# A change to a kernel

A Trainium2 kernel in raw Bass. Each change is traced through the code before it is run; then its result is given, and at the end why.

## The inputs

From the reference program:

~~~python
kernel_name = 'mk_dlrm_tower_d1_rec_r8_aa4b4a'
~~~

The reference program's inputs, by name, type and shape:

~~~text
dense_ctx: float32 [1024, 16]
ids: int32 [1024, 32]
tbl_0: float32 [12500, 32]
tbl_1: float32 [1000, 32]
tbl_2: float32 [125000, 32]
tbl_3: float32 [1250, 32]
tbl_4: float32 [125000, 32]
tbl_5: float32 [1250, 32]
tbl_6: float32 [1000, 32]
tbl_7: float32 [1250, 32]
tbl_8: float32 [1000, 32]
tbl_9: float32 [125000, 32]
tbl_10: float32 [125000, 32]
tbl_11: float32 [125000, 32]
tbl_12: float32 [1000, 32]
tbl_13: float32 [12500, 32]
tbl_14: float32 [1250, 32]
tbl_15: float32 [12500, 32]
tbl_16: float32 [125000, 32]
tbl_17: float32 [12500, 32]
tbl_18: float32 [12500, 32]
tbl_19: float32 [12500, 32]
tbl_20: float32 [12500, 32]
tbl_21: float32 [1000, 32]
tbl_22: float32 [12500, 32]
tbl_23: float32 [1000, 32]
tbl_24: float32 [12500, 32]
tbl_25: float32 [1250, 32]
tbl_26: float32 [12500, 32]
tbl_27: float32 [1000, 32]
tbl_28: float32 [1250, 32]
tbl_29: float32 [1250, 32]
tbl_30: float32 [1250, 32]
tbl_31: float32 [1250, 32]
W_top1: float32 [272, 512]
b_top1: float32 [512]
W_top2: float32 [512, 256]
b_top2: float32 [256]
W_top3: float32 [256, 1]
L0_rec_filter_0: float32 [1, 1024, 128]
L0_rec_filter_1: float32 [1, 4096, 128]
~~~

## The kernel

This version passes the check below.

~~~python
from contextlib import ExitStack
from typing import NamedTuple
import numpy as np
import concourse.bass as bass
from concourse import mybir
P = 128
F32 = mybir.dt.float32
F32R = mybir.dt.float32r
I32 = mybir.dt.int32
U32 = mybir.dt.uint32
ALU = mybir.AluOpType
ACT = mybir.ActivationFunctionType
AX = mybir.AxisListType.X
FIELDS = 32
DIM = 32
BATCH = 1024
UNITS = 128
DENSE = 16
HID1, HID2 = 512, 256
BTILES = BATCH // P
QD = 4
QUADS = DIM // QD
ITERS = BTILES * QUADS
LAST_SHIFT = FIELDS // 2
SHIFTS = P // FIELDS
CHUNKS = LAST_SHIFT // SHIFTS + 1
LAST_ROWS = FIELDS // 2
ROUNDS = CHUNKS + 2
GROUP = 4
STEPS = QD * FIELDS // GROUP
BANKS = STEPS // 2
TILE_BANKS = BANKS // QD
MACS = BANKS * GROUP
SLOTS = 8
POOL_OPS = 6
MLP_PE, MLP_ACT = 4, 9
class Quad(NamedTuple):
    n: object
    bt: object
    q: object
    prepares: bool
    mixes: bool
    sums: bool
    opens: bool
    closes: bool
def quads(engine):
    yield Quad(0, 0, 0, True, False, False, True, False)
    yield Quad(1, 0, 1, True, True, False, False, False)
    with engine.Fori(2, QUADS) as q:
        yield Quad(q, 0, q, True, True, True, False, False)
    with engine.Fori(1, BTILES) as bt:
        yield Quad(bt * QUADS, bt, 0, True, True, True, True, False)
        yield Quad(bt * QUADS + 1, bt, 1, True, True, True, False, True)
        with engine.Fori(2, QUADS) as q:
            yield Quad(bt * QUADS + q, bt, q, True, True, True, False, False)
    yield Quad(ITERS, BTILES, 0, False, True, True, True, False)
    yield Quad(ITERS + 1, BTILES, 1, False, False, True, False, True)
def wait(engine, semaphore, count):
    if isinstance(count, int) and count <= 0:
        return
    engine.wait_ge(semaphore, count)
def selection_matrices():
    s, m = np.divmod(np.arange(P), FIELDS)
    takes = [m] + [m + SHIFTS * t + s for t in range(CHUNKS)]
    ones = np.arange(FIELDS)[:, None, None] == np.stack(takes)[None] % FIELDS
    return np.ascontiguousarray(np.concatenate([ones, ones]).astype(np.float32))
def build_program(nc, dense, ids, tables, w1t, b1t, w2t, b2t, w3t, filter0, filter1, selection, out):
    ctx = ExitStack()
    with ctx:
        def sb(name, shape, dt=F32):
            return ctx.enter_context(nc.sbuf_tensor(name, shape, dt))
        def ps(name):
            return ctx.enter_context(nc.psum_tensor(name, [P, 512], F32))
        def sem(name):
            return ctx.enter_context(nc.semaphore(name))
        ids_sb = sb("ids_sb", [P, BTILES, FIELDS], I32)
        idx_now = sb("idx_now", [P, FIELDS], I32)
        e_land = sb("e_land", [P, FIELDS, DIM])
        e_cur = sb("e_cur", [P, DIM, FIELDS])
        e_quad = sb("e_quad", [P, QD, SHIFTS, FIELDS])
        parts = sb("parts", [2 * FIELDS, 512], F32R)
        select_raw = sb("select_raw", [2 * FIELDS, CHUNKS + 1, P])
        select = sb("select", [2 * FIELDS, CHUNKS + 1, P], F32R)
        x0 = sb("x0", [P, QD, FIELDS])
        ident = sb("ident", [P, P])
        fold_a = sb("fold_a", [P, CHUNKS, UNITS])
        fold_b = sb("fold_b", [P, CHUNKS, UNITS])
        w0 = sb("w0", [P, CHUNKS, UNITS])
        base_t = sb("base_t", [P, 512])
        pairs = sb("pairs", [P, 2, 512])
        cur1 = sb("cur1", [P, 512])
        cur1_hi = sb("cur1_hi", [P, 512], F32R)
        cur1_lo = sb("cur1_lo", [P, 512], F32R)
        w1_raw = sb("w1_raw", [P, FIELDS * UNITS])
        w1_hi = sb("w1_hi", [P, FIELDS * UNITS], F32R)
        w1_lo = sb("w1_lo", [P, FIELDS * UNITS], F32R)
        mac = sb("mac", [P, 2, 2, UNITS])
        prod = sb("prod", [P, SLOTS, GROUP * UNITS])
        sum_a = sb("sum_a", [P, GROUP * UNITS])
        sum_b = sb("sum_b", [P, GROUP * UNITS])
        sum_c = sb("sum_c", [P, 2 * UNITS])
        sum_d = sb("sum_d", [P, 2 * UNITS])
        cur2 = sb("cur2", [P, QD, UNITS])
        acc1 = sb("acc1", [P, QD, P])
        acc2 = sb("acc2", [P, QD, UNITS])
        sum1 = sb("sum1", [P, P])
        sum2 = sb("sum2", [P, UNITS])
        dense_sb = sb("dense_sb", [P, BTILES, DENSE])
        dense_now = sb("dense_now", [P, DENSE])
        in2_t = sb("in2_t", [P, P])
        in3_t = sb("in3_t", [DENSE, P])
        top1 = sb("top1", [P, 2, HID1])
        top1_d = sb("top1_d", [DENSE, HID1])
        top2 = sb("top2", [P, HID1 // P, HID2])
        top3 = sb("top3", [P, HID2 // P])
        bias1 = sb("bias1", [P, HID1 // P])
        bias2 = sb("bias2", [P, HID2 // P])
        h1_t = sb("h1_t", [P, HID1 // P, P])
        h2_t = sb("h2_t", [P, HID2 // P, P])
        y_sb = sb("y_sb", [1, BATCH])
        mix = [ps(f"mix{i}") for i in range(4)]
        trans = [ps(f"trans{i}") for i in range(2)]
        cur1_ps = ps("cur1_ps")
        mlp_ps = ps("mlp_ps")
        ids_loaded = sem("ids_loaded")
        idx_ready = sem("idx_ready")
        gathered = sem("gathered")
        land_copied = sem("land_copied")
        fold_loaded = sem("fold_loaded")
        fold_zeroed = sem("fold_zeroed")
        select_loaded = sem("select_loaded")
        select_ready = sem("select_ready")
        w0_ready = sem("w0_ready")
        w1_loaded = [sem(f"w1_loaded{i}") for i in range(4)]
        w1_hi_ready = sem("w1_hi_ready")
        w1_lo_ready = sem("w1_lo_ready")
        mlp_loaded = sem("mlp_loaded")
        dense_loaded = sem("dense_loaded")
        ident_steps = sem("ident_steps")
        quad_staged = sem("quad_staged")
        x0_staged = sem("x0_staged")
        transposed = sem("transposed")
        parts_high = sem("parts_high")
        parts_ready = sem("parts_ready")
        base_ready = sem("base_ready")
        pairs_ready = sem("pairs_ready")
        layer1_done = sem("layer1_done")
        cur1_ready = sem("cur1_ready")
        hi_ready = sem("hi_ready")
        lo_ready = sem("lo_ready")
        mix_done = sem("mix_done")
        macs_done = sem("macs_done")
        prods_done = sem("prods_done")
        pool_done = sem("pool_done")
        acc1_added = sem("acc1_added")
        acc1_closed = sem("acc1_closed")
        acc1_zeroed = sem("acc1_zeroed")
        acc2_added = sem("acc2_added")
        acc2_closed = sem("acc2_closed")
        acc2_zeroed = sem("acc2_zeroed")
        dense_ready = sem("dense_ready")
        mlp_pe = sem("mlp_pe")
        mlp_act = sem("mlp_act")
        stored = sem("stored")
        block = ctx.enter_context(nc.Block())
        w1_view = filter1[0].rearrange("(h m) n -> m h n", m=UNITS)
        w0_view = filter0[0]
        W1_PART = FIELDS * UNITS // 4
        def fold_loads():
            for shift in range(LAST_SHIFT + 1):
                t, s = divmod(shift, SHIFTS)
                count = FIELDS if shift < LAST_SHIFT else LAST_ROWS
                for m0, m1, turn in ((0, min(count, FIELDS - shift), 0), (FIELDS - shift, count, FIELDS)):
                    if m0 >= m1:
                        continue
                    a0 = (m0 + shift - turn) * FIELDS + m0
                    b0 = m0 * FIELDS + m0 + shift - turn
                    span = (m1 - m0 - 1) * (FIELDS + 1) + 1
                    rows = slice(FIELDS * s + m0, FIELDS * s + m1)
                    yield fold_a[rows, t, :], w0_view[a0:a0 + span:FIELDS + 1, :]
                    if shift:
                        yield fold_b[rows, t, :], w0_view[b0:b0 + span:FIELDS + 1, :]
        N_FOLD = len(list(fold_loads()))
        @block.sync
        def _(sp):
            sp.dma_start(ids_sb[:], ids.rearrange("(t p) f -> p t f", p=P)).then_inc(ids_loaded, 16)
            sp.dma_start(select_raw[:], selection).then_inc(select_loaded, 16)
            for dst, src in fold_loads():
                sp.dma_start(dst, src).then_inc(fold_loaded, 16)
            sp.dma_start(dense_sb[:], dense.rearrange("(t p) c -> p t c", p=P)).then_inc(dense_loaded, 16)
            sp.dma_start(top1[:], w1t[0:2 * P, :].rearrange("(k p) n -> p k n", p=P)).then_inc(mlp_loaded, 16)
            sp.dma_start(top1_d[:], w1t[2 * P:2 * P + DENSE, :]).then_inc(mlp_loaded, 16)
            sp.dma_start(top2[:], w2t.rearrange("(k p) n -> p k n", p=P)).then_inc(mlp_loaded, 16)
            with nc.allow_non_contiguous_dma(reason="a few hundred words"):
                sp.dma_start(top3[:], w3t.rearrange("(k p) o -> p (k o)", p=P)).then_inc(mlp_loaded, 16)
                sp.dma_start(bias1[:], b1t.rearrange("(k p) -> p k", p=P)).then_inc(mlp_loaded, 16)
                sp.dma_start(bias2[:], b2t.rearrange("(k p) -> p k", p=P)).then_inc(mlp_loaded, 16)
            sp.wait_ge(mlp_act, 1 + MLP_ACT * BTILES)
            sp.dma_start(out.rearrange("b o -> o b"), y_sb[:]).then_inc(stored, 16)
            sp.wait_ge(stored, 16)
        @block.gpsimd
        def _(pool):
            def set_indices(bt):
                nc.gpsimd.tensor_copy(idx_now[:], ids_sb[:, bt, :]).then_inc(idx_ready, 1)
                pool.wait_ge(idx_ready, bt + 1)
            def gather(f):
                nc.gpsimd.indirect_dma_start(
                    out=e_land[:, f, :], out_offset=None, in_=tables[f],
                    in_offset=bass.IndirectOffsetOnAxis(ap=idx_now[:, f:f + 1].bitcast(U32), axis=0),
                ).then_inc(gathered, 16)
            pool.wait_ge(ids_loaded, 16)
            set_indices(0)
            for f in range(FIELDS):
                gather(f)
            nc.gpsimd.memset(ident[:], 0.0).then_inc(ident_steps, 1)
            pool.wait_ge(ident_steps, 1)
            nc.gpsimd.affine_select(out=ident[:], in_=ident[:], compare_op=ALU.not_equal, fill=1.0,
                                    base=0, pattern=[[-1, P]], channel_multiplier=1).then_inc(ident_steps, 1)
            def add_products(quad, j):
                tile = (quad.n - 1) * QD + j
                ops = tile * POOL_OPS
                slot = [(j * TILE_BANKS + i) % SLOTS for i in range(TILE_BANKS)]
                wait(pool, pool_done, ops - POOL_OPS + 3)
                pool.wait_ge(prods_done, tile * 16 + 2 * GROUP)
                nc.gpsimd.tensor_tensor(sum_a[:], prod[:, slot[0], :], prod[:, slot[1], :],
                                        ALU.add).then_inc(pool_done, 1)
                pool.wait_ge(prods_done, tile * 16 + 4 * GROUP)
                nc.gpsimd.tensor_tensor(sum_b[:], prod[:, slot[2], :], prod[:, slot[3], :],
                                        ALU.add).then_inc(pool_done, 1)
                pool.wait_ge(pool_done, ops + 2)
                nc.gpsimd.tensor_tensor(sum_a[:], sum_a[:], sum_b[:], ALU.add).then_inc(pool_done, 1)
                pool.wait_ge(pool_done, ops + 3)
                nc.gpsimd.tensor_tensor(sum_c[:], sum_a[:, 0:2 * UNITS], sum_a[:, 2 * UNITS:],
                                        ALU.add).then_inc(pool_done, 1)
                pool.wait_ge(pool_done, ops + 4)
                pool.wait_ge(macs_done, (tile + 1) * 16)
                nc.gpsimd.tensor_tensor(sum_d[:], sum_c[:], mac[:, j % 2, :, :].rearrange("p a n -> p (a n)"),
                                        ALU.add).then_inc(pool_done, 1)
                pool.wait_ge(pool_done, ops + 5)
                if j == 0:
                    if not isinstance(quad.n, int) or quad.n > 1:
                        pool.wait_ge(acc2_added, quad.n)
                nc.gpsimd.tensor_tensor(cur2[:, j, :], sum_d[:, 0:UNITS], sum_d[:, UNITS:],
                                        ALU.add).then_inc(pool_done, 1)
            def mix_quad(quad, fields):
                for j in range(QD):
                    add_products(quad, j)
                    for f in fields[j::QD]:
                        gather(f)
            def mix_batch_tile(bt, gathers):
                for q in range(QUADS):
                    if gathers and q == 0:
                        pool.wait_ge(land_copied, bt + 1)
                        pool.wait_ge(gathered, 16 * FIELDS * (bt + 1))
                        set_indices(bt + 1)
                    fields = list(range(2 * q * QD, 2 * (q + 1) * QD)) if gathers and q < QUADS // 2 else []
                    mix_quad(Quad(bt * QUADS + q + 1, bt, q, True, True, True, False, False), fields)
            mix_batch_tile(0, True)
            with pool.Fori(1, BTILES - 1) as bt:
                mix_batch_tile(bt, True)
            mix_batch_tile(BTILES - 1, False)
        @block.scalar
        def _(act):
            for i in range(4):
                part = slice(i * W1_PART, (i + 1) * W1_PART)
                act.dma_start(w1_raw[:, part].rearrange("p (h n) -> p h n", n=UNITS),
                              w1_view[:, i * FIELDS // 4:(i + 1) * FIELDS // 4, :]).then_inc(w1_loaded[i], 16)
            act.wait_ge(select_loaded, 16)
            nc.scalar.activation(select[:], select_raw[:], ACT.Copy).then_inc(select_ready, 1)
            for i in range(4):
                part = slice(i * W1_PART, (i + 1) * W1_PART)
                act.wait_ge(w1_loaded[i], 16)
                nc.scalar.activation(w1_hi[:, part], w1_raw[:, part], ACT.Copy).then_inc(w1_hi_ready, 1)
            act.sem_inc(mlp_act, 1)
            act.wait_ge(mlp_loaded, 16 * 6)
            def multiply(quad, a):
                n = quad.n
                bank = (n - 1) * BANKS + a
                j = a // TILE_BANKS
                if a == 0 or a == BANKS // 2:
                    act.wait_ge(x0_staged, 2 * n - 1 if a == 0 else 2 * n)
                act.wait_ge(mix_done, (n - 1) * STEPS + 2 * a + 2)
                wait(act, pool_done, ((n - 1) * QD + j - 2) * POOL_OPS + (1 if a % TILE_BANKS < 2 else 2))
                for i in range(GROUP):
                    h = (a % TILE_BANKS) * 2 * GROUP + GROUP + i
                    nc.scalar.activation(prod[:, a % SLOTS, i * UNITS:(i + 1) * UNITS],
                                         mix[(2 * a + 1) % 4][:, i * UNITS:(i + 1) * UNITS], ACT.Copy,
                                         scale=x0[:, j, h:h + 1]).then_inc(prods_done, 1)
            def split_high(n, half):
                act.wait_ge(cur1_ready, n + 1)
                wait(act, mix_done, (n - 1) * STEPS + (half + 1) * STEPS // 2)
                cols = slice(half * 256, half * 256 + 256)
                nc.scalar.activation(cur1_hi[:, cols], cur1[:, cols], ACT.Copy).then_inc(hi_ready, 1)
            def round_fields(n):
                act.wait_ge(transposed, n * ROUNDS + 1)
                nc.scalar.activation(parts[:], trans[0][0:2 * FIELDS, :], ACT.Copy).then_inc(parts_high, 1)
            def copy_base(n):
                act.wait_ge(transposed, n * ROUNDS + 2)
                wait(act, pairs_ready, n * CHUNKS)
                nc.scalar.activation(base_t[:], trans[1][:], ACT.Copy).then_inc(base_ready, 1)
            def finish_layer1(n):
                act.wait_ge(layer1_done, (n + 1) * CHUNKS)
                wait(act, lo_ready, 2 * n)
                wait(act, acc1_added, n)
                wait(act, hi_ready, 2 * n)
                nc.scalar.activation(cur1[:], cur1_ps[:], ACT.Relu).then_inc(cur1_ready, 1)
                split_high(n, 0)
            def mlp_stage(bt, k):
                u = bt - 1
                act.wait_ge(mlp_pe, 1 + u * MLP_PE + k + 1)
                if k == 0:
                    nc.scalar.activation(in2_t[:], mlp_ps[:, 0:P], ACT.Copy).then_inc(mlp_act, 1)
                    nc.scalar.activation(in3_t[:], mlp_ps[0:DENSE, P:2 * P], ACT.Copy).then_inc(mlp_act, 1)
                elif k == 1:
                    for c in range(HID1 // P):
                        nc.scalar.activation(h1_t[:, c, :], mlp_ps[:, c * P:(c + 1) * P], ACT.Relu,
                                             bias=bias1[:, c:c + 1]).then_inc(mlp_act, 1)
                elif k == 2:
                    for c in range(HID2 // P):
                        nc.scalar.activation(h2_t[:, c, :], mlp_ps[:, c * P:(c + 1) * P], ACT.Relu,
                                             bias=bias2[:, c:c + 1]).then_inc(mlp_act, 1)
                else:
                    nc.scalar.activation(y_sb[0:1, bass.ds(u * P, P)], mlp_ps[0:1, 0:P],
                                         ACT.Copy).then_inc(mlp_act, 1)
            for quad in quads(act):
                n = quad.n
                if not quad.mixes:
                    if quad.prepares:
                        round_fields(n)
                        copy_base(n)
                        finish_layer1(n)
                    else:
                        for k in range(MLP_PE):
                            mlp_stage(quad.bt, k)
                    continue
                for a in range(BANKS):
                    multiply(quad, a)
                    if a == 1:
                        split_high(n - 1, 1)
                    if quad.prepares and a == 2:
                        round_fields(n)
                    if quad.prepares and a == 5:
                        copy_base(n)
                    if quad.prepares and a == 12:
                        finish_layer1(n)
                    if quad.closes and a in (8, 10, 12, 14):
                        mlp_stage(quad.bt, (a - 8) // 2)
        @block.vector
        def _(dve):
            nc.vector.memset(fold_b[0:FIELDS, 0, :], 0.0).then_inc(fold_zeroed, 1)
            nc.vector.memset(acc1[:], 0.0).then_inc(acc1_zeroed, 1)
            nc.vector.memset(acc2[:], 0.0).then_inc(acc2_zeroed, 1)
            dve.sem_inc(acc2_added, 1)
            dve.wait_ge(fold_loaded, 16 * N_FOLD)
            dve.wait_ge(fold_zeroed, 1)
            nc.vector.tensor_tensor(w0[:, 0:4, :], fold_a[:, 0:4, :], fold_b[:, 0:4, :],
                                    ALU.add).then_inc(w0_ready, 1)
            nc.vector.tensor_tensor(w0[0:LAST_ROWS, 4, :], fold_a[0:LAST_ROWS, 4, :], fold_b[0:LAST_ROWS, 4, :],
                                    ALU.add).then_inc(w0_ready, 1)
            for i in range(4):
                part = slice(i * W1_PART, (i + 1) * W1_PART)
                dve.wait_ge(w1_hi_ready, i + 1)
                nc.vector.tensor_tensor(w1_lo[:, part], w1_raw[:, part], w1_hi[:, part].bitcast(F32),
                                        ALU.subtract).then_inc(w1_lo_ready, 1)
            dve.wait_ge(dense_loaded, 16)
            def open_batch_tile(bt):
                dve.wait_ge(gathered, 16 * FIELDS * (bt + 1))
                wait(dve, quad_staged, bt * QUADS)
                nc.vector.tensor_copy(e_cur[:],
                                      e_land[:].rearrange("p f d -> p d f")).then_inc(land_copied, 1)
            def stage_quad(quad):
                n = quad.n
                dve.wait_ge(land_copied, quad.bt + 1)
                wait(dve, transposed, (n - 1) * ROUNDS + 1)
                wait(dve, x0_staged, 2 * n)
                now = e_cur[:, bass.ds(quad.q * QD, QD), :].unsqueeze(2)
                nc.vector.tensor_copy(e_quad[:], now.to_broadcast((P, QD, SHIFTS, FIELDS))).then_inc(quad_staged, 1)
            def split_fields(n):
                dve.wait_ge(parts_high, n + 1)
                low = slice(FIELDS, 2 * FIELDS)
                nc.vector.tensor_tensor(parts[low, :], trans[0][low, :], parts[low, :].bitcast(F32),
                                        ALU.subtract).then_inc(parts_ready, 1)
            def stage_x0(n, half):
                dve.wait_ge(quad_staged, n + 1)
                wait(dve, prods_done, (n - 1) * MACS + (half + 1) * MACS // 2)
                wait(dve, macs_done, (n - 1) * MACS + (half + 1) * MACS // 2)
                nc.vector.tensor_copy(x0[:, 2 * half:2 * half + 2, :],
                                      e_quad[:, 2 * half:2 * half + 2, 0, :]).then_inc(x0_staged, 1)
            def multiply_pairs(n, t):
                rows = P if t < CHUNKS - 1 else LAST_ROWS
                dve.wait_ge(transposed, n * ROUNDS + t + 3)
                if t == 0:
                    dve.wait_ge(base_ready, n + 1)
                wait(dve, layer1_done, n * CHUNKS + max(t - 1, 0))
                nc.vector.tensor_tensor(pairs[0:rows, t % 2, :], trans[t % 2][0:rows, :],
                                        base_t[0:rows, :], ALU.mult).then_inc(pairs_ready, 1)
            def split_low(n, half):
                dve.wait_ge(hi_ready, 2 * n + half + 1)
                wait(dve, mix_done, (n - 1) * STEPS + (half + 1) * STEPS // 2)
                cols = slice(half * 256, half * 256 + 256)
                nc.vector.tensor_tensor(cur1_lo[:, cols], cur1[:, cols], cur1_hi[:, cols].bitcast(F32),
                                        ALU.subtract).then_inc(lo_ready, 1)
            def add_acc1(n, bt):
                dve.wait_ge(cur1_ready, n + 1)
                dve.wait_ge(acc1_zeroed, bt + 1)
                wait(dve, acc1_added, n)
                flat = acc1[:].rearrange("p j b -> p (j b)")
                nc.vector.tensor_tensor(flat, flat, cur1[:], ALU.add).then_inc(acc1_added, 1)
            def close_acc1(bt):
                dve.wait_ge(acc1_added, bt * QUADS)
                dve.wait_ge(mlp_pe, 1 + MLP_PE * (bt - 1))
                nc.vector.tensor_reduce(sum1[:], acc1[:].rearrange("p j b -> p b j"), AX,
                                        ALU.add).then_inc(acc1_closed, 1)
                if not isinstance(bt, int):
                    dve.wait_ge(acc1_closed, bt)
                    nc.vector.memset(acc1[:], 0.0).then_inc(acc1_zeroed, 1)
            def add_acc2(quad):
                n = quad.n
                dve.wait_ge(pool_done, (n - 1) * QD * POOL_OPS)
                dve.wait_ge(acc2_zeroed, quad.bt if quad.opens or quad.closes else quad.bt + 1)
                dve.wait_ge(acc2_added, n - 1)
                nc.vector.scalar_tensor_tensor(acc2[:], cur2[:], 0.0, acc2[:], ALU.max,
                                               ALU.add).then_inc(acc2_added, 1)
            def close_acc2(n, bt):
                dve.wait_ge(acc2_added, n)
                dve.wait_ge(mlp_pe, 1 + MLP_PE * (bt - 1))
                nc.vector.tensor_reduce(sum2[:], acc2[:].rearrange("p j n -> p n j"), AX,
                                        ALU.add).then_inc(acc2_closed, 1)
                nc.vector.tensor_copy(dense_now[:], dense_sb[:, bt - 1, :]).then_inc(dense_ready, 1)
                if not isinstance(bt, int):
                    dve.wait_ge(acc2_closed, bt)
                    nc.vector.memset(acc2[:], 0.0).then_inc(acc2_zeroed, 1)
            def multiply_add(n, e):
                j = e // TILE_BANKS
                if e == 0 or e == BANKS // 2:
                    dve.wait_ge(x0_staged, 2 * n - 1 if e == 0 else 2 * n)
                dve.wait_ge(mix_done, (n - 1) * STEPS + 2 * e + 1)
                if e % TILE_BANKS == 0:
                    wait(dve, pool_done, ((n - 1) * QD + j - 2) * POOL_OPS + 5)
                for i in range(GROUP):
                    k = (e % TILE_BANKS) * GROUP + i
                    h = (e % TILE_BANKS) * 2 * GROUP + i
                    src = mix[(2 * e) % 4][:, i * UNITS:(i + 1) * UNITS]
                    dst = mac[:, j % 2, i % 2, :]
                    scale = x0[:, j, h:h + 1]
                    if k < 2:
                        nc.vector.tensor_scalar(dst, src, scale, None, ALU.mult).then_inc(macs_done, 1)
                    else:
                        dve.wait_ge(macs_done, (n - 1) * MACS + e * GROUP + i - 1)
                        nc.vector.scalar_tensor_tensor(dst, src, scale, dst, ALU.mult,
                                                       ALU.add).then_inc(macs_done, 1)
            for quad in quads(dve):
                n = quad.n
                if not quad.mixes:
                    if quad.prepares:
                        open_batch_tile(0)
                        stage_quad(quad)
                        stage_x0(n, 0)
                        split_fields(n)
                        for t in range(CHUNKS):
                            multiply_pairs(n, t)
                        split_low(n, 0)
                        add_acc1(n, quad.bt)
                    else:
                        add_acc2(quad)
                        close_acc2(n, quad.bt)
                    continue
                for e in range(BANKS):
                    multiply_add(n, e)
                    if e == 0:
                        stage_x0(n - 1, 1)
                        if quad.opens:
                            if quad.prepares:
                                open_batch_tile(quad.bt)
                            close_acc1(quad.bt)
                        if quad.prepares:
                            stage_quad(quad)
                    if e == 2:
                        split_low(n - 1, 1)
                    if quad.sums and e == 5:
                        add_acc2(quad)
                        if quad.closes:
                            close_acc2(n, quad.bt)
                    if quad.prepares:
                        if e == 4:
                            split_fields(n)
                        if e in (6, 7, 8, 9, 10):
                            multiply_pairs(n, e - 6)
                        if e == 12:
                            stage_x0(n, 0)
                        if e == 14:
                            split_low(n, 0)
                        if e == 15:
                            add_acc1(n, quad.bt)
        @block.tensor
        def _(pe):
            def transpose_fields(n):
                pe.wait_ge(quad_staged, n + 1)
                wait(pe, pairs_ready, n * CHUNKS)
                for d in range(QD):
                    op = nc.tensor.transpose(trans[0][:, d * P:(d + 1) * P],
                                             e_quad[:, d, :, :].rearrange("p c f -> p (c f)"), ident[:])
                op.then_inc(transposed, 1)
            def place_fields(n, r):
                if r == 1:
                    pe.wait_ge(parts_ready, n + 1)
                    wait(pe, pairs_ready, n * CHUNKS - 1)
                elif r == 3:
                    pe.wait_ge(base_ready, n + 1)
                elif r > 3:
                    pe.wait_ge(pairs_ready, n * CHUNKS + r - 3)
                nc.tensor.matmul(trans[r % 2][:], select[:, r - 1, :], parts[:],
                                 start=True, stop=True).then_inc(transposed, 1)
            def layer1(n, t):
                rows = LAST_ROWS if t == CHUNKS - 1 else P
                pe.wait_ge(pairs_ready, n * CHUNKS + t + 1)
                if t == 0:
                    wait(pe, cur1_ready, n)
                nc.tensor.matmul(cur1_ps[:], w0[0:rows, t, :], pairs[0:rows, t % 2, :],
                                 start=(t == 0), stop=(t == CHUNKS - 1)).then_inc(layer1_done, 1)
            def layer2(n, s):
                j, k = divmod(s, STEPS // QD)
                if k == 0 and j % 2 == 0:
                    pe.wait_ge(lo_ready, 2 * n - 1 if j == 0 else 2 * n)
                bank = (n - 1) * BANKS + s // 2
                wait(pe, prods_done if s % 2 else macs_done, (bank - 1) * GROUP)
                hi, lo = cur1_hi[:, j * P:(j + 1) * P], cur1_lo[:, j * P:(j + 1) * P]
                cols = slice(k * GROUP * UNITS, (k + 1) * GROUP * UNITS)
                nc.tensor.matmul(mix[s % 4][:], hi, w1_hi[:, cols], start=True, stop=False)
                nc.tensor.matmul(mix[s % 4][:], hi, w1_lo[:, cols], start=False, stop=False)
                nc.tensor.matmul(mix[s % 4][:], lo, w1_hi[:, cols], start=False, stop=True).then_inc(mix_done, 1)
            def mlp_stage(bt, k):
                u = bt - 1
                if k == 0:
                    pe.wait_ge(acc2_closed, bt)
                    pe.wait_ge(dense_ready, bt)
                    pe.wait_ge(mlp_act, 1 + u * MLP_ACT)
                    nc.tensor.transpose(mlp_ps[:, 0:P], sum2[:], ident[:])
                    nc.tensor.transpose(mlp_ps[0:DENSE, P:2 * P], dense_now[:], ident[:]).then_inc(mlp_pe, 1)
                elif k == 1:
                    pe.wait_ge(acc1_closed, bt)
                    pe.wait_ge(mlp_act, 1 + u * MLP_ACT + 2)
                    for c in range(HID1 // P):
                        cols = slice(c * P, (c + 1) * P)
                        nc.tensor.matmul(mlp_ps[:, cols], top1[:, 0, cols], sum1[:], start=True, stop=False)
                        nc.tensor.matmul(mlp_ps[:, cols], top1[:, 1, cols], in2_t[:], start=False, stop=False)
                        op = nc.tensor.matmul(mlp_ps[:, cols], top1_d[:, cols], in3_t[:], start=False, stop=True)
                    op.then_inc(mlp_pe, 1)
                elif k == 2:
                    pe.wait_ge(mlp_act, 1 + u * MLP_ACT + 6)
                    for c in range(HID2 // P):
                        cols = slice(c * P, (c + 1) * P)
                        for i in range(HID1 // P):
                            op = nc.tensor.matmul(mlp_ps[:, cols], top2[:, i, cols], h1_t[:, i, :],
                                                  start=(i == 0), stop=(i == HID1 // P - 1))
                    op.then_inc(mlp_pe, 1)
                else:
                    pe.wait_ge(mlp_act, 1 + u * MLP_ACT + 8)
                    for i in range(HID2 // P):
                        op = nc.tensor.matmul(mlp_ps[0:1, 0:P], top3[:, i:i + 1], h2_t[:, i, :],
                                              start=(i == 0), stop=(i == HID2 // P - 1))
                    op.then_inc(mlp_pe, 1)
            ROUND_AT = {5: 0, 10: 1, 11: 2, 14: 3, 17: 4, 19: 5, 21: 6}
            LAYER1_AT = {18: 0, 20: 1, 22: 2, 24: 3, 26: 4}
            MLP_AT = {17: 0, 20: 1, 24: 2, 28: 3}
            pe.sem_inc(mlp_pe, 1)
            pe.wait_ge(ident_steps, 2)
            for quad in quads(pe):
                n = quad.n
                if not quad.mixes:
                    if quad.prepares:
                        pe.wait_ge(w0_ready, 2)
                        transpose_fields(n)
                        pe.wait_ge(select_ready, 1)
                        for r in range(1, ROUNDS):
                            place_fields(n, r)
                            if r >= 3:
                                layer1(n, r - 3)
                        layer1(n, CHUNKS - 1)
                        pe.wait_ge(w1_lo_ready, 4)
                        pe.wait_ge(mlp_loaded, 16 * 6)
                    else:
                        for k in range(MLP_PE):
                            mlp_stage(quad.bt, k)
                    continue
                for s in range(STEPS):
                    if quad.prepares and s in ROUND_AT:
                        if ROUND_AT[s] == 0:
                            transpose_fields(n)
                        else:
                            place_fields(n, ROUND_AT[s])
                    if quad.prepares and s in LAYER1_AT:
                        layer1(n, LAYER1_AT[s])
                    if quad.closes and s in MLP_AT:
                        mlp_stage(quad.bt, MLP_AT[s])
                    layer2(n, s)
def kernel(**inputs):
    import concourse.bacc as bacc
    from concourse.bass_utils import run_bass_kernel_spmd
    nc = bacc.Bacc("TRN2", target_bir_lowering=False, num_devices=1)
    names = (["dense_ctx", "ids"] + [f"tbl_{f}" for f in range(FIELDS)]
             + ["W_top1", "b_top1", "W_top2", "b_top2", "W_top3", "L0_rec_filter_0", "L0_rec_filter_1"])
    arrays, aps = {}, {}
    for name in names:
        a = np.ascontiguousarray(inputs[name])
        arrays[f"in_{name}"] = a
        aps[name] = nc.dram_tensor(f"in_{name}", a.shape, mybir.dt.from_np(a.dtype), kind="ExternalInput").ap()
    arrays["selection"] = selection_matrices()
    selection = nc.dram_tensor("selection", arrays["selection"].shape, F32, kind="ExternalInput").ap()
    out = nc.dram_tensor("out_y", (BATCH, 1), F32, kind="ExternalOutput").ap()
    build_program(nc, aps["dense_ctx"], aps["ids"], [aps[f"tbl_{f}"] for f in range(FIELDS)],
                  aps["W_top1"], aps["b_top1"], aps["W_top2"], aps["b_top2"], aps["W_top3"],
                  aps["L0_rec_filter_0"], aps["L0_rec_filter_1"], selection, out)
    result = run_bass_kernel_spmd(nc, [arrays], core_ids=[0])
    return result.results[0]["out_y"]
~~~

## The check

Each version is built for the chip and then run in the instruction-level simulator with its race detector on. The run must end, and the outputs must be finite and agree with the reference within bounds. A version can fail by a data race, a semaphore race, a deadlock, NaN or inf, wrong values, a read of memory that it has not written, or a refusal by the build. The simulator fills memory that was never written with NaN and refuses most reads of bytes that still belong to an earlier tile. The race detector takes semaphore waits and drains, with what follows from them, as order. Queue order serves between TensorE's matmuls and transposes, except in the row-tile case below; on another engine it does not order a compute instruction's write after an earlier compute instruction's read, whatever the distance. It also counts as data races, when nothing orders them, two engines on one PSUM bank and 32-partition quadrant, reads included; two matmuls from different row tiles of one tiling mode into one bank and quadrant; and two Pool instructions in which different Q7 cores both read or both write the same 16 partitions, the cores being counted from each operand's start partition. A wait on an engine's compute instruction covers its earlier compute instructions. Most reads of SBUF or PSUM bytes last written under another tensor's name are refused, padding included.

## Change 1, to the kernel above

~~~diff
--- before.py
+++ after.py
@@ -34,6 +34,13 @@
 SLOTS = 8
 POOL_OPS = 6
 MLP_PE, MLP_ACT = 4, 9
+ROUND_AT = [6, 11, 12, 15, 18, 20, 22]
+LAYER1_AT = [19, 21, 23, 25, 27]
+MLP_PE_AT = [17, 20, 24, 28]
+X0_HIGH_AT, HIGH1_AT, ROUND_FIELDS_AT, COPY_BASE_AT, X0_LOW_AT, FINISH_AT = 0, 1, 3, 6, 12, 13
+MLP_ACT_AT = [9, 11, 13, 15]
+OPEN_AT, LOW1_AT, SPLIT_AT, ACC2_AT, ACC1_AT, LOW0_AT = 0, 2, 4, 5, 3, 14
+PAIRS_AT = [6, 7, 8, 9, 10]
 class Quad(NamedTuple):
     n: object
     bt: object
@@ -97,9 +104,7 @@
         mac = sb("mac", [P, 2, 2, UNITS])
         prod = sb("prod", [P, SLOTS, GROUP * UNITS])
         sum_a = sb("sum_a", [P, GROUP * UNITS])
-        sum_b = sb("sum_b", [P, GROUP * UNITS])
         sum_c = sb("sum_c", [P, 2 * UNITS])
-        sum_d = sb("sum_d", [P, 2 * UNITS])
         cur2 = sb("cur2", [P, QD, UNITS])
         acc1 = sb("acc1", [P, QD, P])
         acc2 = sb("acc2", [P, QD, UNITS])
@@ -219,41 +224,42 @@
             def add_products(quad, j):
                 tile = (quad.n - 1) * QD + j
                 ops = tile * POOL_OPS
-                slot = [(j * TILE_BANKS + i) % SLOTS for i in range(TILE_BANKS)]
+                slot = [prod[:, (j * TILE_BANKS + i) % SLOTS, :] for i in range(TILE_BANKS)]
+                pool.wait_ge(prods_done, tile * 16 + 3 * GROUP)
                 wait(pool, pool_done, ops - POOL_OPS + 3)
-                pool.wait_ge(prods_done, tile * 16 + 2 * GROUP)
-                nc.gpsimd.tensor_tensor(sum_a[:], prod[:, slot[0], :], prod[:, slot[1], :],
+                nc.gpsimd.tensor_tensor(sum_a[:], slot[1], slot[2], ALU.add).then_inc(pool_done, 1)
+                pool.wait_ge(prods_done, tile * 16 + 4 * GROUP)
+                pool.wait_ge(pool_done, ops + 1)
+                nc.gpsimd.tensor_tensor(sum_a[:], sum_a[:], slot[3], ALU.add).then_inc(pool_done, 1)
+                pool.wait_ge(pool_done, ops + 2)
+                nc.gpsimd.tensor_tensor(sum_c[:], sum_a[:, 0:2 * UNITS], sum_a[:, 2 * UNITS:],
                                         ALU.add).then_inc(pool_done, 1)
-                pool.wait_ge(prods_done, tile * 16 + 4 * GROUP)
-                nc.gpsimd.tensor_tensor(sum_b[:], prod[:, slot[2], :], prod[:, slot[3], :],
-                                        ALU.add).then_inc(pool_done, 1)
-                pool.wait_ge(pool_done, ops + 2)
-                nc.gpsimd.tensor_tensor(sum_a[:], sum_a[:], sum_b[:], ALU.add).then_inc(pool_done, 1)
                 pool.wait_ge(pool_done, ops + 3)
-                nc.gpsimd.tensor_tensor(sum_c[:], sum_a[:, 0:2 * UNITS], sum_a[:, 2 * UNITS:],
+                nc.gpsimd.tensor_tensor(sum_c[:], sum_c[:], slot[0][:, 2 * UNITS:],
                                         ALU.add).then_inc(pool_done, 1)
                 pool.wait_ge(pool_done, ops + 4)
                 pool.wait_ge(macs_done, (tile + 1) * 16)
-                nc.gpsimd.tensor_tensor(sum_d[:], sum_c[:], mac[:, j % 2, :, :].rearrange("p a n -> p (a n)"),
+                nc.gpsimd.tensor_tensor(sum_c[:], sum_c[:], mac[:, j % 2, :, :].rearrange("p a n -> p (a n)"),
                                         ALU.add).then_inc(pool_done, 1)
                 pool.wait_ge(pool_done, ops + 5)
-                if j == 0:
-                    if not isinstance(quad.n, int) or quad.n > 1:
-                        pool.wait_ge(acc2_added, quad.n)
-                nc.gpsimd.tensor_tensor(cur2[:, j, :], sum_d[:, 0:UNITS], sum_d[:, UNITS:],
+                if j == 0 and (not isinstance(quad.n, int) or quad.n > 1):
+                    pool.wait_ge(acc2_added, quad.n)
+                nc.gpsimd.tensor_tensor(cur2[:, j, :], sum_c[:, 0:UNITS], sum_c[:, UNITS:],
                                         ALU.add).then_inc(pool_done, 1)
             def mix_quad(quad, fields):
                 for j in range(QD):
                     add_products(quad, j)
                     for f in fields[j::QD]:
                         gather(f)
+            FIELDS_AT = [list(range(FIELDS))[i * FIELDS // (QUADS - 1):(i + 1) * FIELDS // (QUADS - 1)]
+                         for i in range(QUADS - 1)] + [[]]
             def mix_batch_tile(bt, gathers):
                 for q in range(QUADS):
                     if gathers and q == 0:
                         pool.wait_ge(land_copied, bt + 1)
                         pool.wait_ge(gathered, 16 * FIELDS * (bt + 1))
                         set_indices(bt + 1)
-                    fields = list(range(2 * q * QD, 2 * (q + 1) * QD)) if gathers and q < QUADS // 2 else []
+                    fields = FIELDS_AT[q] if gathers else []
                     mix_quad(Quad(bt * QUADS + q + 1, bt, q, True, True, True, False, False), fields)
             mix_batch_tile(0, True)
             with pool.Fori(1, BTILES - 1) as bt:
@@ -279,13 +285,27 @@
                 j = a // TILE_BANKS
                 if a == 0 or a == BANKS // 2:
                     act.wait_ge(x0_staged, 2 * n - 1 if a == 0 else 2 * n)
-                act.wait_ge(mix_done, (n - 1) * STEPS + 2 * a + 2)
-                wait(act, pool_done, ((n - 1) * QD + j - 2) * POOL_OPS + (1 if a % TILE_BANKS < 2 else 2))
+                act.wait_ge(mix_done, (n - 1) * STEPS + 2 * a + 1)
+                wait(act, pool_done, ((n - 1) * QD + j - 2) * POOL_OPS + (5, 1, 1, 2)[a % TILE_BANKS])
                 for i in range(GROUP):
-                    h = (a % TILE_BANKS) * 2 * GROUP + GROUP + i
+                    h = (a % TILE_BANKS) * 2 * GROUP + i
                     nc.scalar.activation(prod[:, a % SLOTS, i * UNITS:(i + 1) * UNITS],
-                                         mix[(2 * a + 1) % 4][:, i * UNITS:(i + 1) * UNITS], ACT.Copy,
+                                         mix[(2 * a) % 4][:, i * UNITS:(i + 1) * UNITS], ACT.Copy,
                                          scale=x0[:, j, h:h + 1]).then_inc(prods_done, 1)
+            def stage_quad(quad):
+                n = quad.n
+                act.wait_ge(land_copied, quad.bt + 1)
+                wait(act, transposed, (n - 1) * ROUNDS + 1)
+                wait(act, x0_staged, 2 * n)
+                now = e_cur[:, bass.ds(quad.q * QD, QD), :].unsqueeze(2)
+                nc.scalar.activation(e_quad[:], now.to_broadcast((P, QD, SHIFTS, FIELDS)),
+                                     ACT.Copy).then_inc(quad_staged, 1)
+            def stage_x0(n, half):
+                act.wait_ge(quad_staged, n + 1)
+                wait(act, prods_done, (n - 1) * MACS + (half + 1) * MACS // 2)
+                wait(act, macs_done, (n - 1) * MACS + (half + 1) * MACS // 2)
+                nc.scalar.activation(x0[:, 2 * half:2 * half + 2, :], e_quad[:, 2 * half:2 * half + 2, 0, :],
+                                     ACT.Copy).then_inc(x0_staged, 1)
             def split_high(n, half):
                 act.wait_ge(cur1_ready, n + 1)
                 wait(act, mix_done, (n - 1) * STEPS + (half + 1) * STEPS // 2)
@@ -326,7 +346,9 @@
                 n = quad.n
                 if not quad.mixes:
                     if quad.prepares:
+                        stage_quad(quad)
                         round_fields(n)
+                        stage_x0(n, 0)
                         copy_base(n)
                         finish_layer1(n)
                     else:
@@ -335,16 +357,23 @@
                     continue
                 for a in range(BANKS):
                     multiply(quad, a)
-                    if a == 1:
+                    if a == X0_HIGH_AT:
+                        stage_x0(n - 1, 1)
+                        if quad.prepares:
+                            stage_quad(quad)
+                    if a == HIGH1_AT:
                         split_high(n - 1, 1)
-                    if quad.prepares and a == 2:
-                        round_fields(n)
-                    if quad.prepares and a == 5:
-                        copy_base(n)
-                    if quad.prepares and a == 12:
-                        finish_layer1(n)
-                    if quad.closes and a in (8, 10, 12, 14):
-                        mlp_stage(quad.bt, (a - 8) // 2)
+                    if quad.prepares:
+                        if a == ROUND_FIELDS_AT:
+                            round_fields(n)
+                        if a == COPY_BASE_AT:
+                            copy_base(n)
+                        if a == X0_LOW_AT:
+                            stage_x0(n, 0)
+                        if a == FINISH_AT:
+                            finish_layer1(n)
+                    if quad.closes and a in MLP_ACT_AT:
+                        mlp_stage(quad.bt, MLP_ACT_AT.index(a))
         @block.vector
         def _(dve):
             nc.vector.memset(fold_b[0:FIELDS, 0, :], 0.0).then_inc(fold_zeroed, 1)
@@ -368,24 +397,11 @@
                 wait(dve, quad_staged, bt * QUADS)
                 nc.vector.tensor_copy(e_cur[:],
                                       e_land[:].rearrange("p f d -> p d f")).then_inc(land_copied, 1)
-            def stage_quad(quad):
-                n = quad.n
-                dve.wait_ge(land_copied, quad.bt + 1)
-                wait(dve, transposed, (n - 1) * ROUNDS + 1)
-                wait(dve, x0_staged, 2 * n)
-                now = e_cur[:, bass.ds(quad.q * QD, QD), :].unsqueeze(2)
-                nc.vector.tensor_copy(e_quad[:], now.to_broadcast((P, QD, SHIFTS, FIELDS))).then_inc(quad_staged, 1)
             def split_fields(n):
                 dve.wait_ge(parts_high, n + 1)
                 low = slice(FIELDS, 2 * FIELDS)
                 nc.vector.tensor_tensor(parts[low, :], trans[0][low, :], parts[low, :].bitcast(F32),
                                         ALU.subtract).then_inc(parts_ready, 1)
-            def stage_x0(n, half):
-                dve.wait_ge(quad_staged, n + 1)
-                wait(dve, prods_done, (n - 1) * MACS + (half + 1) * MACS // 2)
-                wait(dve, macs_done, (n - 1) * MACS + (half + 1) * MACS // 2)
-                nc.vector.tensor_copy(x0[:, 2 * half:2 * half + 2, :],
-                                      e_quad[:, 2 * half:2 * half + 2, 0, :]).then_inc(x0_staged, 1)
             def multiply_pairs(n, t):
                 rows = P if t < CHUNKS - 1 else LAST_ROWS
                 dve.wait_ge(transposed, n * ROUNDS + t + 3)
@@ -400,9 +416,9 @@
                 cols = slice(half * 256, half * 256 + 256)
                 nc.vector.tensor_tensor(cur1_lo[:, cols], cur1[:, cols], cur1_hi[:, cols].bitcast(F32),
                                         ALU.subtract).then_inc(lo_ready, 1)
-            def add_acc1(n, bt):
+            def add_acc1(n, zeroed):
                 dve.wait_ge(cur1_ready, n + 1)
-                dve.wait_ge(acc1_zeroed, bt + 1)
+                dve.wait_ge(acc1_zeroed, zeroed)
                 wait(dve, acc1_added, n)
                 flat = acc1[:].rearrange("p j b -> p (j b)")
                 nc.vector.tensor_tensor(flat, flat, cur1[:], ALU.add).then_inc(acc1_added, 1)
@@ -434,17 +450,20 @@
                 j = e // TILE_BANKS
                 if e == 0 or e == BANKS // 2:
                     dve.wait_ge(x0_staged, 2 * n - 1 if e == 0 else 2 * n)
-                dve.wait_ge(mix_done, (n - 1) * STEPS + 2 * e + 1)
+                dve.wait_ge(mix_done, (n - 1) * STEPS + 2 * e + 2)
                 if e % TILE_BANKS == 0:
                     wait(dve, pool_done, ((n - 1) * QD + j - 2) * POOL_OPS + 5)
                 for i in range(GROUP):
                     k = (e % TILE_BANKS) * GROUP + i
-                    h = (e % TILE_BANKS) * 2 * GROUP + i
-                    src = mix[(2 * e) % 4][:, i * UNITS:(i + 1) * UNITS]
+                    h = (e % TILE_BANKS) * 2 * GROUP + GROUP + i
+                    src = mix[(2 * e + 1) % 4][:, i * UNITS:(i + 1) * UNITS]
                     dst = mac[:, j % 2, i % 2, :]
                     scale = x0[:, j, h:h + 1]
                     if k < 2:
-                        nc.vector.tensor_scalar(dst, src, scale, None, ALU.mult).then_inc(macs_done, 1)
+                        dve.wait_ge(prods_done, ((n - 1) * QD + j) * 16 + k + 1)
+                        first = prod[:, (j * TILE_BANKS) % SLOTS, k * UNITS:(k + 1) * UNITS]
+                        nc.vector.scalar_tensor_tensor(dst, src, scale, first, ALU.mult,
+                                                       ALU.add).then_inc(macs_done, 1)
                     else:
                         dve.wait_ge(macs_done, (n - 1) * MACS + e * GROUP + i - 1)
                         nc.vector.scalar_tensor_tensor(dst, src, scale, dst, ALU.mult,
@@ -454,44 +473,35 @@
                 if not quad.mixes:
                     if quad.prepares:
                         open_batch_tile(0)
-                        stage_quad(quad)
-                        stage_x0(n, 0)
                         split_fields(n)
                         for t in range(CHUNKS):
                             multiply_pairs(n, t)
                         split_low(n, 0)
-                        add_acc1(n, quad.bt)
                     else:
                         add_acc2(quad)
                         close_acc2(n, quad.bt)
                     continue
                 for e in range(BANKS):
+                    if e == OPEN_AT and quad.opens and quad.prepares:
+                        open_batch_tile(quad.bt)
                     multiply_add(n, e)
-                    if e == 0:
-                        stage_x0(n - 1, 1)
+                    if e == LOW1_AT:
+                        split_low(n - 1, 1)
+                    if e == ACC1_AT:
+                        add_acc1(n - 1, quad.bt if quad.opens else quad.bt + 1)
                         if quad.opens:
-                            if quad.prepares:
-                                open_batch_tile(quad.bt)
                             close_acc1(quad.bt)
-                        if quad.prepares:
-                            stage_quad(quad)
-                    if e == 2:
-                        split_low(n - 1, 1)
-                    if quad.sums and e == 5:
+                    if quad.sums and e == ACC2_AT:
                         add_acc2(quad)
                         if quad.closes:
                             close_acc2(n, quad.bt)
                     if quad.prepares:
-                        if e == 4:
+                        if e == SPLIT_AT:
                             split_fields(n)
-                        if e in (6, 7, 8, 9, 10):
-                            multiply_pairs(n, e - 6)
-                        if e == 12:
-                            stage_x0(n, 0)
-                        if e == 14:
+                        if e in PAIRS_AT:
+                            multiply_pairs(n, PAIRS_AT.index(e))
+                        if e == LOW0_AT:
                             split_low(n, 0)
-                        if e == 15:
-                            add_acc1(n, quad.bt)
         @block.tensor
         def _(pe):
             def transpose_fields(n):
@@ -523,7 +533,7 @@
                 if k == 0 and j % 2 == 0:
                     pe.wait_ge(lo_ready, 2 * n - 1 if j == 0 else 2 * n)
                 bank = (n - 1) * BANKS + s // 2
-                wait(pe, prods_done if s % 2 else macs_done, (bank - 1) * GROUP)
+                wait(pe, macs_done if s % 2 else prods_done, (bank - 1) * GROUP)
                 hi, lo = cur1_hi[:, j * P:(j + 1) * P], cur1_lo[:, j * P:(j + 1) * P]
                 cols = slice(k * GROUP * UNITS, (k + 1) * GROUP * UNITS)
                 nc.tensor.matmul(mix[s % 4][:], hi, w1_hi[:, cols], start=True, stop=False)
@@ -560,9 +570,6 @@
                         op = nc.tensor.matmul(mlp_ps[0:1, 0:P], top3[:, i:i + 1], h2_t[:, i, :],
                                               start=(i == 0), stop=(i == HID2 // P - 1))
                     op.then_inc(mlp_pe, 1)
-            ROUND_AT = {5: 0, 10: 1, 11: 2, 14: 3, 17: 4, 19: 5, 21: 6}
-            LAYER1_AT = {18: 0, 20: 1, 22: 2, 24: 3, 26: 4}
-            MLP_AT = {17: 0, 20: 1, 24: 2, 28: 3}
             pe.sem_inc(mlp_pe, 1)
             pe.wait_ge(ident_steps, 2)
             for quad in quads(pe):
@@ -585,14 +592,14 @@
                     continue
                 for s in range(STEPS):
                     if quad.prepares and s in ROUND_AT:
-                        if ROUND_AT[s] == 0:
+                        if s == ROUND_AT[0]:
                             transpose_fields(n)
                         else:
-                            place_fields(n, ROUND_AT[s])
+                            place_fields(n, ROUND_AT.index(s))
                     if quad.prepares and s in LAYER1_AT:
-                        layer1(n, LAYER1_AT[s])
-                    if quad.closes and s in MLP_AT:
-                        mlp_stage(quad.bt, MLP_AT[s])
+                        layer1(n, LAYER1_AT.index(s))
+                    if quad.closes and s in MLP_PE_AT:
+                        mlp_stage(quad.bt, MLP_PE_AT.index(s))
                     layer2(n, s)
 def kernel(**inputs):
     import concourse.bacc as bacc
~~~

### Trace

1. The hunks, in order.
   - Schedule constants are added. `sum_b` and `sum_d` go.
   - Pool `add_products`: slots, waits and scratch (`sum_a`, `sum_c`) are rewritten. Gathers spread through `FIELDS_AT`.
   - ACT `multiply`: takes even `mix` banks, with new `pool_done` counts.
   - `stage_quad` and `stage_x0` move from DVE to ACT (`e_quad`, `x0`, `quad_staged`, `x0_staged`).
   - ACT schedule: `round_fields` at a=3, `copy_base` at 6, `finish_layer1` at 13, MLP at 9/11/13/15.
   - DVE: `add_acc1` moves to the next mix at e=3, `open_batch_tile` goes ahead of `multiply_add(n, 0)`, and `multiply_add` takes odd banks and adds `prod` slot 0.
   - PE: `macs_done`/`prods_done` swap in `layer2`; rounds and layer 1 move one step later.

2. Arithmetic. Even step s=2a has k=2(a%4), so its fields start at 8(a%4), matching ACT's `h`. The odd step starts at 8(e%4)+4, matching DVE's. Slot 0 columns 0:256 enter `mac` through `first` for k=0,1; columns 256:512 enter through `slot[0][:, 2 * UNITS:]`. Slots 1, 2, 3 enter `sum_a`, which folds into `sum_c`; `mac` is added, then the halves. Every one of the 32 products is counted once.

3. Pool scratch. For tile 5, ops=30. Op 1 writes `sum_a` after `pool_done`≥27, past op 3 of tile 4, the last reader. Op 2 waits 31, op 3 waits 32 and writes `sum_c`, whose last reader was op 6 of tile 4 (count 30). Ops 4, 5, 6 wait 33, 34, 35. All operands start at partition 0, so each Q7 core keeps its own 16 partitions. Slots 1 and 2 need `prods_done`≥tile*16+12, slot 3 +16. Ordered throughout.

4. Can ACT overwrite a slot early? Tile j reuses the slots of tile j-2. Slots 1 and 2 have their one read in op 1 (count 1), slot 3 in op 2 (count 2). Slot 0 is read by op 4 and by DVE; its count is 5, and op 5 waited `macs_done, (tile + 1) * 16`, so both readers are finished. For n=1, j=0,1 the counts are -7 and -1 at most for slot 0 and are skipped; j=2 waits 5.

5. DVE's new read: `prods_done, ((n - 1) * QD + j) * 16 + k + 1`. For n=2, j=1, k=0 that is 81, exactly the first activation of a=4. Legality: one PSUM tensor, one SBUF tensor and an SBUF pointer scalar, all starting at partition 0; the Trainium skill limits VectorE to one PSUM tensor input. `mac` reuse still waits op 5 at e%4==0; k=2 waits the k=0 write by count.

6. PSUM `mix`. Step s reuses the bank of s-4. Even: `prods_done`≥(bank-1)*4 covers ACT through bank-2; odd likewise with `macs_done`. ACT waits mix 2a+1, DVE 2e+2. No two engines share a bank unsynchronised.

7. `x0` on ACT. In mix n at a=0, `stage_x0(n-1, 1)` waits `prods_done` and `macs_done`≥(n-1)*64, ending all previous uses of the high half. At a=12, `stage_x0(n, 0)` waits +32, ending tiles 0 and 1. Readers wait 2n-1 and 2n on both engines. `stage_quad` then waits `x0_staged`≥2n and `transposed`≥(n-1)*7+1 before overwriting `e_quad`. The activation's input has three free dimensions with a zero step, the same pattern DVE used; a Copy SBUF to SBUF is legal on ScalarE. First writes: n=0 stages before `round_fields`.

8. `e_cur`: is the cross-engine reuse ordered? `open_batch_tile(bt)` waits `quad_staged`≥8*bt, i.e. ACT's read for n=8bt-1. ACT in mix 8bt waits `land_copied`≥bt+1. Both directions have a wait.

9. Does opening before `multiply_add(n, 0)` deadlock? At n=8, DVE waits `gathered`≥1024. `FIELDS_AT` splits 0..31 at 0,4,9,13,18,22,27,32 over q=0..6, so the last gather follows pool quad 7. That quad needs products of mix 7, complete on ACT and DVE before their mix 8 waits, and `acc2_added`≥7, given in mix 7 at e=5. ACT stops at a=0's `stage_quad` and PE at s=6 at the latest until then; neither feeds quad 7. No cycle.

10. The PE/ACT/DVE schedule, mix n.
    - Transpose at s=6 needs ACT a=0 (mix 1). ACT a=3 needs mix 7. DVE split at e=4 needs mix 10. Place r=1 at s=11, r=2 at 12.
    - ACT a=6 needs mix 13; r=3 at s=15 waits for it, and `layer2(14)` asked only a≤5.
    - Pairs t=0 at e=6 (mix 14, r=2 issued); t=2 at e=8 needs r=4 (s=18) and layer1(0) (s=19), where s=18 needs a≤7; t=3 at e=9 needs layer1(1) at s=21, reached with a≤8, e≤7; t=4 at e=10 needs s=22 and s=23, reached with a≤9, e≤8.
    - layer1(4) at s=27 needs pairs at e=10 and `layer2(25)`, e≤10. ACT a=13 needs mix 27, then `layer1_done` from s=27. `split_low` at e=14 follows ACT a=13. No back edge.

11. `acc1`. In mix n, `add_acc1(n-1)` waits `cur1_ready`≥n and `acc1_added`≥n-1. For n=8, opens: zeroed=1, then `close_acc1(1)` waits `acc1_added`≥8, which this add supplies. n=9 waits zeroed 2, after the memset. n=64: zeroed=8, which is 1 plus seven memsets. `finish_layer1(n)` at a=13 waits `acc1_added`≥n, given at e=3 of the same mix, so `cur1` is not overwritten early.

12. MLP at n=8bt+1: PE k=0 at s=17 follows `acc2_closed` at e=5; ACT a=9 needs mix 19; k=1 at s=20; a=11 needs mix 23; k=2 at s=24; a=13 follows `finish_layer1`; k=3 at s=28; a=15 needs mix 31. In this order each wait looks back.

13. Pool op 6 of j=0 waits `acc2_added`≥n from e=5. ACT a=8 and DVE e=8 ask only op 5 of that tile; a=12 asks tile 1, which needs e=5, already behind DVE's path. Pool's wait cannot close a loop.

14. Weighing. Each moved producer took its waits along, and each reused buffer has a covering count. The riskiest new access is ACT overwriting `prod` slot 0, now read by both Pool and DVE; the 5 in `(5, 1, 1, 2)[a % TILE_BANKS]`, with op 5's `macs_done` wait, closes it. Summation order changes only rounding. The forecast is a pass.

Verdict before the run: it passes the check (chance of passing: 89 in 100).

### Result

The version passed the check.

## Why change 1 passed

A near version failed with a data race:

~~~text
PsumBankConflict: PSUM bank conflict (core 0): PE WRITE(mix0) and the earlier Activation READ(mix0) both use PSUM bank 0, partitions 0-31, and nothing orders them: the earlier instruction is Activation instruction #19 and engine PE is only synchronized with Activation instructions through #17.
Prior Instruction I-2703 : ACT Activation out=[dt.float32@prod_set+384:[[4096, 128], [1, 128]]] in=[dt.float32@mix0_set+384:[[512, 128], [1, 128]], 0, dt.float32@x0_set+3:[[128, 128], [1, 1]], 0] func=ActivationFunctionType.Copy  update:S[prods_done]++1
[cut]
~~~

From that version to this one:

~~~diff
--- before.py
+++ after.py
@@ -534,5 +534,5 @@
                     pe.wait_ge(lo_ready, 2 * n - 1 if j == 0 else 2 * n)
                 bank = (n - 1) * BANKS + s // 2
-                wait(pe, prods_done if s % 2 else macs_done, (bank - 1) * GROUP)
+                wait(pe, macs_done if s % 2 else prods_done, (bank - 1) * GROUP)
                 hi, lo = cur1_hi[:, j * P:(j + 1) * P], cur1_lo[:, j * P:(j + 1) * P]
                 cols = slice(k * GROUP * UNITS, (k + 1) * GROUP * UNITS)
~~~

Where it could most easily have broken is the exchange of the `mix` banks. ACT now reads `mix[(2 * a) % 4]` and DVE `mix[(2 * e + 1) % 4]`, so PE's reuse wait had to be exchanged too: `wait(pe, macs_done if s % 2 else prods_done, (bank - 1) * GROUP)`.

In the first mix (n=1), step s=4 rewrites `mix0`. There `bank` is 2, so PE waits `prods_done` ≥ 4, which covers all four activations of a=0.

The near version had the two names the other way round, so s=4 waited `macs_done` ≥ 4. Those counts come from DVE's reads of `mix1`. They order ACT only through `dve.wait_ge(prods_done, ((n - 1) * QD + j) * 16 + k + 1)`, which for k=1 asks 2.

The message fits. The unordered read, Activation #19, has input `mix0_set+384` and scale `x0_set+3`, so it is i=3 of a=0. PE was synchronized only through #17, two earlier, hence i=1. The message, as cut here, does not show the PE instruction; likely it is the first matmul of s=4.

The message gives the rule for bank 0, partitions 0-31. The Trainium skill (PSUM) likewise says that two engines at once on one bank and quadrant collide. The near version on a chip: not run.

The trace in hindsight. The forecast was right. Step 6 decided it: even steps wait `prods_done`≥(bank-1)*4, "covers ACT through bank-2", and odd steps likewise with `macs_done`. The near version's fault is exactly the loss of that pairing.

Step 14 ranked the overwrite of `prod` slot 0 as the riskiest access; that one is closed by the 5 in `(5, 1, 1, 2)[a % TILE_BANKS]`, but the near version's run shows that the `mix` wait can break as well.

The pass also settles, for the simulator, step 9's question of a deadlock at the earlier `open_batch_tile`.

To carry over. When two engines exchange the PSUM banks they read, check that the writer's reuse wait for each bank counts the semaphore of that bank's new reader; a chained wait through the other engine may cover only part of the reads.
